# A change to a kernel

A Trainium2 kernel in raw Bass. Each change is traced through the code before it is run; then its result is given, and at the end why.

## The inputs

From the reference program:

~~~python
kernel_name = 'mk_hybrid_d1_jaxref_r4_891d67'
~~~

The reference program's inputs, by name, type and shape:

~~~text
L0_attn_a_x: float32 [8, 512, 256]
L0_attn_a_w_qkv: float32 [256, 3072]
L0_attn_a_w_out: float32 [1024, 256]
L0_attn_a_b_out: float32 [256]
L0_attn_b_w_aq: float32 [256, 8, 128]
L0_attn_b_w_ak: float32 [256, 8, 128]
L0_attn_b_w_av: float32 [256, 8, 128]
L0_attn_b_w_ao: float32 [8, 128, 256]
L0_ffn_norm_w: float32 [256]
L0_ffn_gate_w: float32 [8, 256]
L0_ffn_gate_b: float32 [8]
L0_ffn_mlp1_w: float32 [8, 512, 256]
L0_ffn_mlp1_b: float32 [8, 512]
L0_ffn_mlp2_w: float32 [8, 256, 256]
L0_ffn_mlp2_b: float32 [8, 256]
~~~

## The kernel

This version passes the check below. Parts that the changes do not touch are left out, as marked.

~~~python
from contextlib import ExitStack
from math import log2
import numpy as np
import concourse.bass as bass
from concourse import mybir
F32 = mybir.dt.float32
F32R = mybir.dt.float32r
I32 = mybir.dt.int32
U32 = mybir.dt.uint32
ALU = mybir.AluOpType
ACT = mybir.ActivationFunctionType
AX = mybir.AxisListType.X
NB, N, D = 8, 512, 256
TT = N // 128
NT = NB * TT
E, HID = 8, 256
NS = 2 * NT + E - 1
NSP = 72
WIDE = 1280
OFF = [0, 128, 384, 768]
PTO = [0, 512, 1024, 896]
LIMIT, ALPHA = 7.0, 1.702
C_ID, C_IOTA, C_TRI, C_P, C_TOK, C_I8 = 0, 128, 256, 384, 385, 417
C_N = 432
class Sem:
    def __init__(self, h, step):
        self.h, self.step, self.n = h, step, 0
    def tick(self):
        self.n += self.step
        return (self, self.n)
class Queue:
    def __init__(self):
        self.items, self.waited = [], {}
    def wait(self, *tokens):
        for t in tokens:
            if t is None:
                continue
            if isinstance(t, list):
                self.wait(*t)
                continue
            s, v = t
            if self.waited.get(id(s), 0) < v:
                self.waited[id(s)] = v
                self.items.append(lambda e, s=s, v=v: e.wait_ge(s.h, v))
    def go(self, fn, *tokens, sig=None):
        self.wait(*tokens)
        if sig is None:
            self.items.append(fn)
            return None
        t = sig.tick()
        self.items.append(lambda e: fn(e).then_inc(sig.h, sig.step))
        return t
    def play(self, e):
        for f in self.items:
            f(e)
def program(nc, T):
    ctx = ExitStack()
    PE, AC, DV, PO, SP = Queue(), Queue(), Queue(), Queue(), Queue()
    sems = {}
    def S(name, step=1):
        if name not in sems:
            sems[name] = Sem(ctx.enter_context(nc.semaphore(name)), step)
        return sems[name]
    def dma(dst, src, name, *tokens):
        return SP.go(lambda e: e.dma_start(dst, src), *tokens, sig=S(name, 16))
    def dram(name, shape):
        return nc.dram_tensor(name, shape, F32).ap()
    with ctx:
        def sb(name, shape, dt=F32, c=ctx):
            return c.enter_context(nc.sbuf_tensor(name, shape, dt))
        bank = [ctx.enter_context(nc.psum_tensor(f"bank{i}", [128, 512], F32)) for i in range(8)]
# ... lines 72 to 75 left out
        cst = sb("cst", [128, C_N])
# ... lines 77 to 83 left out
        base = nc.sbuf_base
# ... lines 85 to 91 left out
        WO = sb("WO", [128, 8, D])
# ... lines 93 to 99 left out
        idx = sb("idx", [128, NSP], I32)
# ... lines 101 to 107 left out
        def bias_rows():
            braw = stage[:, 0, 0:48]
            t = dma(braw, T["mlp_b"], "d_b0")
            t_bh = AC.go(lambda e: e.copy(bh[:], braw), t, sig=S("a_bh"))
            t_bl = DV.go(lambda e: e.tensor_tensor(bl[:], braw, bh[:].bitcast(F32), ALU.subtract), t_bh, t, sig=S("v_bl"))
            dma(bD[0].rearrange("(p n) -> p n", p=128), bh[:].bitcast(F32), "d_b1", t_bh)
            dma(bD[1].rearrange("(p n) -> p n", p=128), bl[:].bitcast(F32), "d_b1", t_bl)
        wsplit, t_raw, wo_free, t_gw = {}, {}, {}, []
        def load_raw(ph, last_proj):
            return [[dma(raw1[:, 4 * i:4 * i + 4], T["w1"][:, 4 * i:4 * i + 4], f"d_raw{ph}{i}", last_proj)
                     for i in range(2)], dma(raw2, T["w2"].rearrange("p x k n -> p (x k n)"), f"d_raw{ph}2", last_proj)]
# ... lines 119 to 121 left out
            def load(n):
                c, kc = parts[n]
                loaded.append(dma(slots[n % ns], T["qkv"][ph][:, kc, c * 512:(c + 1) * 512], f"d_st{ph}_{n % ns}",
                                  free[n % ns], extra))
# ... lines 126 to 140 left out
        def attention(ph, start, t_prev):
            A = ph == 0
            HU = 2 if A else 1
            KD = 64 if A else 128
            NU = NB * 8
            c = ExitStack()
            def b(name, shape, dt=F32):
                return sb(f"{name}_{ph}", shape, dt, c)
            with c:
                tab = b("tab", [128, 16, 512]) if A else b("tab", [128, 3, 512])
                NX = 2 if A else 3
                X = b("X", [128, NX, TT, D])
# ... lines 153 to 156 left out
                V = b("V", [128, 2, TT, 512])
                NP = 3 if A else 2
                P = b("P", [128, NP, WIDE])
                PT = b("PT", [128, 2, WIDE])
                OT = b("OT", [128, 8, 512])
# ... lines 162 to 209 left out
                B_Q, B_S, B_T, B_O, B_M = (0, 1), (2, 3), (4, 5), 6, 7
                cnt = {"s": 0, "t": 0}
                def tick(n=1):
                    while jobs and n:
                        n -= 1
                        if next(jobs[0], jobs) is jobs:
                            jobs.pop(0)
                def need(what, key):
                    while key not in what:
                        tick()
# ... lines 220 to 240 left out
                def gather_y(bt):
                    for t in range(TT):
                        g = bt * TT + t
                        for j in range(2):
                            t_yg[g] = PO.go(lambda e, t=t, j=j, g=g: e.indirect_dma_start(
                                yg[:, t, j, :], None, yD[0], bass.IndirectOffsetOnAxis(ap=dI[:, j, g:g + 1], axis=0)),
                                yg_free[t], t_prev, sig=S(f"d_yg{t}", 16))
                            yield
# ... lines 249 to 268 left out
                def pre(bt):
                    k = bt % NX
                    tn = yield from norm(0, lambda t: X[:, k, t], xn, t_x[bt], xn_used[0])
                    t_xpre[bt] = tn
                    if A:
                        for t in range(TT):
                            t_xpre[bt] = PO.go(lambda e, t=t: e.tensor_tensor(X[:, k, t], X[:, k, t], bout[:], ALU.add),
                                               tn, sig=S("p_xb"))
                    t_xn[bt] = tn
                def transpose4(src, kc, ready):
                    for t in range(TT):
                        tp = PE.go(lambda e, t=t: e.transpose(bank[B_M][:, t * 128:(t + 1) * 128],
                                                             src[:, t, kc * 128:(kc + 1) * 128], ident),
                                   ready, bank_free[B_M], sig=S("m_tr") if t == TT - 1 else None)
                    return tp
                def xpose(bt, kc):
                    need(t_xn, bt)
                    tp = transpose4(xn, kc, t_xn[bt])
                    if kc == 1:
                        xn_used[0] = tp
                    a = AC.go(lambda e: e.copy(xTh[:, kc], bank[B_M][:]), tp, xT_used[0], sig=S("a_xT"))
                    v = DV.go(lambda e: e.tensor_tensor(xTl[:, kc], bank[B_M][:], xTh[:, kc].bitcast(F32),
                                                        ALU.subtract), a, xT_used[0], sig=S("v_xT"))
                    bank_free[B_M] = [v]
                    t_xT[bt] = [a, v]
                def mm3(out, lh, ll, rh, rl, first, last, sig, *tok):
                    PE.go(lambda e: e.matmul(out, lh, rh, start=first, stop=False), *tok)
                    PE.go(lambda e: e.matmul(out, lh, rl, start=False, stop=False))
                    return PE.go(lambda e: e.matmul(out, ll, rh, start=False, stop=last), sig=sig if last else None)
                def proj_v(u, ts4):
                    bt, p = divmod(u, 8)
                    g = u // 4
                    vk = g % 2
                    c0 = 2048 + (p // 4) * 512
                    for t in ts4:
                        bk = bank[B_Q[t % 2]]
                        ts = slice(t * 128, (t + 1) * 128)
                        for kc in range(2):
# ... lines 307 to 312 left out
                        else:
                            a = AC.go(lambda e, t=t, bk=bk: e.copy(V[:, vk, t], bk[:]), tp, v_used.get(g - 2),
                                      sig=S("a_v"))
                        bank_free[B_Q[t % 2]] = [a]
                        t_v.setdefault(g, []).append(a)
                    xT_used[0] = tp
                def proj_qk(u, j, later=False):
                    bt, p = divmod(u, 8)
                    k = u % 2
                    H, L = ((Qh, Ql), (Kh, Kl))[j]
                    bk = bank[B_Q[j]]
                    c0 = j * 1024 + p * 128
                    for kc in range(2):
                        tp = mm3(bk[:], Wh[:, kc, c0:c0 + 128], Wl[:, kc, c0:c0 + 128], xTh[:, kc], xTl[:, kc],
                                 kc == 0, kc == 1, S("m_qk"), wsplit[(ph, 2 * j + p // 4)], t_xT[bt], bank_free[B_Q[j]])
                    xT_used[0] = tp
                    used = qk_used.get(u - 2)
                    t_q.setdefault(u, [])
                    if A:
                        a = AC.go(lambda e: e.copy(H[:, k], bk[:]), tp, used, sig=S("a_qk"))
                        def low():
                            v = DV.go(lambda e: e.tensor_tensor(L[:, k], bk[:], H[:, k].bitcast(F32), ALU.subtract), a,
                                      used, sig=S("v_qk"))
                            bank_free[B_Q[j]] = [v]
                            t_q[u].extend([a, v])
                        lows.append(low)
                        return
                    rj = rp[:, j]
                    def rope():
                        DV.go(lambda e: e.tensor_tensor(rj[:, 0], bk[:], tab[:, 1], ALU.mult), tp, rope_free[j],
                              sig=S("v_rp"))
                        DV.go(lambda e: e.tensor_tensor(rj[0:64, 1], bk[64:128, :], tab[64:128, 2], ALU.mult),
                              sig=S("v_rp"))
                        v = DV.go(lambda e: e.tensor_tensor(rj[64:128, 1], bk[0:64, :], tab[0:64, 2], ALU.mult),
                                  sig=S("v_rp"))
                        bank_free[B_Q[j]] = [v]
                        g = PO.go(lambda e: e.tensor_tensor(rf[:, j], rj[:, 0], rj[:, 1], ALU.add), v, rf_free[j],
                                  sig=S("p_rf"))
                        rope_free[j] = rope_done[j] = g
                    if j and later:
                        lows.append(rope)
                    else:
                        rope()
                def proj(u, early=lambda: None, later=False):
                    if u % 4 == 0:
                        early()
                        proj_v(u, range(TT))
                    proj_qk(u, 0)
                    tick()
                    if u % 4:
                        early()
                    proj_qk(u, 1, later)
                rope_done = [None, None]
                def rope_split(u):
                    k = u % 2
                    for j, (H, L) in enumerate(((Qh, Ql), (Kh, Kl))):
                        used = qk_used.get(u - 2)
                        a = AC.go(lambda e, H=H, j=j: e.copy(H[:, k], rf[:, j]), rope_done[j], used, sig=S("a_qk"))
                        l = PO.go(lambda e, H=H, L=L, j=j: e.tensor_tensor(
                            L[:, k], rf[:, j], H[:, k].bitcast(F32), ALU.subtract), a, used, sig=S("p_lo"))
                        rf_free[j] = [a, l]
                        t_q[u] += [a, l]
                rope_free, rf_free = [None, None], [None, None]
                def scores(h, between=()):
                    between = list(between)
                    u, hl = divmod(h, HU)
                    k = u % 2
                    r = slice(64 * hl, 64 * hl + 64) if A else slice(0, 128)
                    pb = h % NP
                    tb = tab[:, h % 16] if A else tab[:, 0]
                    for t in reversed(range(TT)):
                        s = B_S[cnt["s"] % 2]
                        cnt["s"] += 1
                        w = (t + 1) * 128
                        ts = slice(t * 128, w)
                        tp = mm3(bank[s][:, 0:w], Qh[r, k, ts], Ql[r, k, ts], Kh[r, k, 0:w], Kl[r, k, 0:w],
                                 True, True, S("m_s"), t_q[u], bank_free[s])
                        v = DV.go(lambda e, s=s, w=w, t=t: e.tensor_tensor_reduce(
                            out=P[:, pb, OFF[t]:OFF[t] + w], in0=bank[s][:, 0:w], in1=tb[:, 512 - w:512], scale=1.0,
                            scalar=-3e38, op0=ALU.add, op1=ALU.max, accum_out=mx[:, pb, t:t + 1]),
                            tp, t_tab[h % 16 // 4 if A else 0], p_used.get(h - NP), sig=S("v_mx"))
                        bank_free[s] = [v]
                        if lows and h > 1 and t == (1 if A else 3):
                            lows.pop(0)()
                        if between:
                            between.pop(0)()
                        tick()
                    qk_used[u] = tp
                    sc = 0.125 if A else 1.0 / 128
                    t_nm[h] = DV.go(lambda e: e.tensor_scalar(nm[:, pb], mx[:, pb], -sc, None, ALU.mult), v, sig=S("v_nm"))
                t_nm, lows = {}, []
                def exps(h):
                    pb = h % NP
                    sc = 0.125 if A else 1.0 / 128
                    for t in range(TT):
                        ps = P[:, pb, OFF[t]:OFF[t] + (t + 1) * 128]
                        a = AC.go(lambda e, ps=ps, t=t: e.activation(ps, ps, ACT.Exp, bias=nm[:, pb, t:t + 1], scale=sc,
                                                                     accum_out=rs[:, pb, t:t + 1]), t_nm[h], sig=S("a_exp"))
                    p_exp[h] = a
                def scale(h):
                    pb = h % NP
                    r = DV.go(lambda e: e.reciprocal(rc[:, pb], rs[:, pb]), p_exp[h], sig=S("v_rc"))
                    for t in range(TT):
                        ps = P[:, pb, OFF[t]:OFF[t] + (t + 1) * 128]
                        v = DV.go(lambda e, ps=ps, t=t: e.tensor_scalar(ps, ps, rc[:, pb, t:t + 1], None, ALU.mult),
                                  r, sig=S("v_sc"))
                    p_ready[h] = v
                def flip(h):
# ... lines 421 to 423 left out
                    def part(cs):
# ... lines 425 to 427 left out
                        for cc in cs:
                            for t in range(cc, TT):
                                lastone = cc == cs[-1] and t == TT - 1
                                tp = PE.go(lambda e, at=at, s=s, t=t, cc=cc: e.transpose(
                                    bank[s][:, at:at + 128], P[:, pb, OFF[t] + cc * 128:OFF[t] + cc * 128 + 128], ident),
                                    p_ready[h], bank_free[s], sig=S("m_t") if lastone else None)
                                at += 128
                        dst = PT[:, pt, PTO[cs[0]]:PTO[cs[0]] + at]
                        x = AC.go(lambda e: e.copy(dst, bank[s][:, 0:at]), tp, pt_used.get(h - 2), sig=S("a_pt"))
                        bank_free[s] = [x]
                        p_used[h] = tp
                        pt_ready[h].append(x)
                    return [lambda cs=cs: part(cs) for cs in ((0,), (1, 3), (2,))]
                def attend(u):
                    bt, p = divmod(u, 8)
                    g = u // 4
                    vk = g % 2
                    o = bank[B_O]
                    for cc in range(TT):
                        for hl in range(HU):
# ... lines 448 to 451 left out
                            lastone = cc == TT - 1 and hl == HU - 1
                            tp = PE.go(lambda e, out=out, cc=cc, col=col, h=h, w=w: e.matmul(
                                out, V[:, vk, cc, col:col + KD], PT[:, h % 2, PTO[cc]:PTO[cc] + w],
                                start=cc == 0, stop=cc == TT - 1), pt_ready[h], t_v[g], bank_free[B_O],
# ... lines 456 to 458 left out
                    if u % 4 == 3:
                        v_used[g] = tp
                    a = AC.go(lambda e: e.copy(OT[:, p], o[:]), tp, ot_used.get(bt - 1), sig=S("a_o"))
                    bank_free[B_O] = [a]
                    t_ot[(bt, p)] = a
                t_ot = {}
                t_x1 = {}
                def outproj(bt, half):
                    for t2 in range(2):
                        t = half * 2 + t2
                        for ch in range(8):
                            tp = PE.go(lambda e, t=t, t2=t2, ch=ch: e.matmul(
                                bank[B_M][:, t2 * 256:t2 * 256 + 256], OT[:, ch, t * 128:(t + 1) * 128], WO[:, ch],
                                start=ch == 0, stop=ch == 7), t_ot[(bt, ch)], t_wo, bank_free[B_M],
                                sig=S("m_y") if t2 == 1 and ch == 7 else None)
                    if half == 1:
                        ot_used[bt] = tp
                    add_x(bt, half, tp)
                def add_x(bt, half, tp):
                    k = bt % NX
                    v = DV.go(lambda e: e.tensor_tensor(X[:, k, 2 * half:2 * half + 2], bank[B_M][:].rearrange(
                        "p (t d) -> p t d", t=2), X[:, k, 2 * half:2 * half + 2], ALU.add), tp, t_xpre[bt], sig=S("v_x1"))
                    bank_free[B_M] = [v]
                    if half:
                        t_x1[bt] = v
                hold = {"hh": None, "xs": None, "xl": None, "hT": None, "lg": None}
                t_hh = {}
                def gate_norm(bt):
                    k = bt % NX
                    tn = yield from norm(1, lambda t: X[:, k, t], xl, t_x1[bt], (xn_used if A else xl_used)[0])
                    for t in range(TT):
                        ta = AC.go(lambda e, t=t: e.activation(xs[:, t], xl[:, t], ACT.Square,
                                                               accum_out=ss[:, t:t + 1]), tn, hold["xs"], sig=S("a_ss"))
                    tg = PO.go(lambda e: e.tensor_scalar(ves[:, 1], ss[:], 1.0 / D, float(np.finfo(np.float32).eps),
                                                         ALU.mult, ALU.add), ta, sig=S("p_v2"))
                    tg = PO.go(lambda e: e.tensor_tensor(r2[:], ves[:, 1], mhalf[:], ALU.pow), tg, sig=S("p_r2"))
                    for _ in range(6 if A else 3):
                        yield
                    yield
                    for t in range(TT):
                        th = DV.go(lambda e, t=t: e.scalar_tensor_tensor(hh[:, t], xl[:, t], r2[:, t:t + 1], nw[:],
                                                                         ALU.mult, ALU.mult), tg, hold["hh"], t_gw, sig=S("v_h"))
                        if t % 2:
                            yield
# ... lines 503 to 511 left out
                def gate_flip(bt, kc):
                    need(t_hh, bt)
                    tp = transpose4(hh, kc, t_hh[bt])
                    a = AC.go(lambda e: e.copy(hT[:, kc], bank[B_M][:]), tp, hold["hT"], sig=S("a_hT"))
                    bank_free[B_M] = [a]
                    t_hT[bt] = a
                    if kc == 1:
                        hold["hh"] = hold["hh"] + [tp]
                def gate_top(bt):
                    for t in range(TT):
                        for kc in range(2):
                            tp = PE.go(lambda e, t=t, kc=kc: e.matmul(
                                bank[B_M][:, t * E:(t + 1) * E], hT[:, kc, t * 128:(t + 1) * 128], gw[:, kc],
                                start=kc == 0, stop=kc == 1), t_hT[bt], t_gw, bank_free[B_M],
                                sig=S("m_lg") if t == TT - 1 and kc == 1 else None)
                    hold["hT"] = tp
                    v = DV.go(lambda e: e.tensor_tensor(lg[:], bank[B_M][:, 0:TT * E].rearrange("p (t k) -> p t k", k=E),
                                                        gb[:].rearrange("p (a k) -> p a k", a=1).broadcast_to(
                                                            [128, TT, E]), ALU.add), tp, t_gw, hold["lg"], sig=S("v_lg"))
                    bank_free[B_M] = [v]
                    jobs.insert(0, top(bt, v))
                def top(bt, v):
                    yield
                    for t in range(TT):
                        v1 = DV.go(lambda e, t=t: e.max(v8[:, t], lg[:, t]), v, sig=S("v_m8"))
                    yield
                    for t in range(TT):
                        v2 = DV.go(lambda e, t=t: e.max_index(i8[:, t], v8[:, t], lg[:, t]), v1, sig=S("v_i8"))
                    yield
                    v2 = DV.go(lambda e: e.tensor_copy(if8[:], i8[:]), v2, sig=S("v_if"))
                    v3 = DV.go(lambda e: e.tensor_tensor(dv[:], v8[:, :, 1], v8[:, :, 0], ALU.subtract), v1, sig=S("v_dv"))
                    g0 = bt * TT
                    io = cst[:, C_I8:C_I8 + E].rearrange("p (a k) -> p a k", a=1).broadcast_to([128, TT, E])
                    for j, M in enumerate((M1, M2)):
                        m = DV.go(lambda e, j=j, M=M: e.tensor_tensor(
                            M[:, g0:g0 + TT], io, if8[:, :, j:j + 1].broadcast_to([128, TT, E]), ALU.is_equal),
                            v2, sig=S("v_M"))
                    a = AC.go(lambda e: e.activation(dv[:], dv[:], ACT.Exp), v3, sig=S("a_ev"))
                    yield
                    yield
                    v4 = DV.go(lambda e: e.tensor_scalar(w1[:, g0:g0 + TT], dv[:], 1.0, None, ALU.add), a, sig=S("v_w"))
                    v5 = DV.go(lambda e: e.reciprocal(w1[:, g0:g0 + TT], w1[:, g0:g0 + TT]), v4, sig=S("v_w"))
                    v6 = DV.go(lambda e: e.tensor_tensor(w2[:, g0:g0 + TT], w1[:, g0:g0 + TT], dv[:], ALU.mult), v5,
                               sig=S("v_w"))
                    hold["lg"] = v6
                    t_M[bt] = m
                t_M = {}
                if not A:
                    jobs.append(gather_y(0))
                jobs.append(load_x(0))
                jobs.append(pre(0))
                xpose(0, 0)
                xpose(0, 1)
                if A:
                    for _ in range(6):
                        next(weights)
                proj(0)
                if not A:
                    rope_split(0)
                while lows:
                    lows.pop(0)()
                for h in range(HU):
                    scores(h)
                    exps(h)
                if A:
                    for _ in weights:
                        pass
                    bias_rows()
                proj(1)
                while lows:
                    lows.pop(0)()
                if A:
                    proj_qk(2, 0)
                if not A:
                    rope_split(1)
                for h in range(HU):
                    scale(h)
                PF = 2 if A else 3
                for u in range(NU):
                    bt, p = divmod(u, 8)
                    nx = bt + 1 < NB
                    if A and p == 2 and nx:
                        jobs.append(load_x(bt + 1))
                    if not A and bt >= 1:
                        if p == 0:
                            outproj(bt - 1, 0)
                        elif p == PF + 1:
                            gate_top(bt - 1)
                    for hl in range(HU):
                        h = u * HU + hl
                        n = h + HU
                        more = [lambda: xpose(bt + 1, 1)] if A and p == 5 and hl == 1 and nx else []
                        if n < NU * HU:
                            fl = flip(h)
                            scores(n, fl[:1] + more + fl[1:])
                        else:
                            for f in flip(h):
                                f()
                        if not A:
                            tick()
                            if u >= 1 and u + 2 < NU:
                                rope_split(u + 2)
                        if n < NU * HU:
                            exps(n)
                        if A and HU <= n - 1 < NU * HU:
                            scale(n - 1)
                        if A and u % 4 == 2 and u + 2 < NU:
                            proj_v(u + 2, (2 * hl, 2 * hl + 1))
                        if A and u + 2 + hl < NU:
                            proj_qk(u + 2 + hl, 1 - hl)
                        if A and p == 5 and hl == 0 and nx:
                            xpose(bt + 1, 0)
                        if A and p == 0 and bt >= 1:
                            outproj(bt - 1, hl)
                        if A and p == PF and bt >= 1 and hl == 0:
                            gate_flip(bt - 1, 0)
                    if not A and p == 0 and bt >= 1:
                        outproj(bt - 1, 1)
                    if p == 0 and bt >= 1:
                        jobs.insert(0, gate_norm(bt - 1))
                    if not A and u == 0:
                        jobs += [gather_y(1), load_x(1), pre(1)]
                    if not A and bt >= 1 and p == PF:
                        gate_flip(bt - 1, 0)
                    if u == 0 and not A:
                        proj(2)
                        rope_split(2)
                    early = (lambda: scale(n)) if not A and n < NU * HU else (lambda: None)
                    if A:
                        pass
                    elif u + 3 < NU:
                        proj(u + 3, early)
                    else:
                        early()
# ... lines 646 to 650 left out
                    if A and p == 2 and nx:
                        jobs.append(pre(bt + 1))
                    if not A and p == 4 and nx:
                        xpose(bt + 1, 0)
                    if u == (NU - 3 if A else NU - 4):
                        t_raw[ph] = load_raw(ph, xT_used[0])
                    if A:
                        tick()
                    attend(u)
                    tick()
                    if not A and p == 4 and nx:
                        xpose(bt + 1, 1)
                    if not A and p == 5 and bt + 2 < NB:
                        jobs += [gather_y(bt + 2), load_x(bt + 2), pre(bt + 2)]
                bt = NB - 1
                outproj(bt, 0)
                outproj(bt, 1)
                jobs.append(gate_norm(bt))
                gate_flip(bt, 0)
                gate_flip(bt, 1)
                gate_top(bt)
                need(t_M, bt)
                t_M = t_M[bt]
            ends = [S(n) for n in sems if n[0] in "mavpd"]
            return [(s, s.n) for s in ends if s.n], t_M
        def experts(ph, t_end, t_M, last):
            c = ExitStack()
            def b(name, shape, dt=F32):
                return sb(f"{name}f_{ph}", shape, dt, c)
            with c:
                W1h = b("W1h", [128, E, 2, 512], F32R)
                W1l = b("W1l", [128, E, 2, 512], F32R)
                W2 = b("W2", [128, E, 2, D])
                BR = b("BR", [2, E * 768], F32R)
                on2 = b("on2", [2, 128], F32R)
                Ms = b("Ms", [128, NT, E])
                Tt = b("Tt", [128, NT, E])
                inc = b("inc", [128, NT, E])
                tmp = b("tmp", [128, NT, E])
                tm2 = b("tm2", [128, NT, E])
                one = b("one", [128, NT])
                n8 = b("n8", [128, 4, E])
                ni = b("ni", [128, E], I32)
                dF = b("dF", [128, 2, NT])
                ia = b("ia", [128, 2, NT], I32)
                fa = b("fa", [128, 2, NT])
                fb = b("fb", [128, 2, NT])
                ob = b("ob", [128, 4, 128], F32R)
                oa = b("oa", [128, 4, NSP], F32R)
                se = b("se", [1, NSP, E])
                ef = b("ef", [1, NSP])
                G = b("G", [128, 4, D])
                XTh = b("XTh", [128, 2, 2, 128], F32R)
                XTl = b("XTl", [128, 2, 2, 128], F32R)
                gl = b("gl", [128, 2, HID])
                li = b("li", [128, 2, HID])
                sg = b("sg", [128, 2, HID])
                ac = b("ac", [128, 2, HID])
                AT = b("AT", [128, 2, 2, 128])
                Y = b("Y", [128, 2, D])
                for q in (PE, AC, DV, PO, SP):
                    q.wait(t_end)
                v = DV.go(lambda e: e.tensor_tensor(Ms[:], M1[:], M2[:], ALU.add), t_M, sig=S("r_v"))
                flat = Ms[:].rearrange("p t k -> p (t k)")
                ones = b("ones", [128, 128])
                vo = DV.go(lambda e: e.memset(ones[:], 1.0), sig=S("r_v"))
                von = DV.go(lambda e: e.memset(one[:], 1.0), sig=S("r_v"))
                PE.go(lambda e: e.matmul(bank[0][:, 0:256], cst[:, C_TRI:C_TRI + 128], flat, start=True, stop=True), v, vo)
                t_rk = PE.go(lambda e: e.matmul(bank[1][:, 0:256], ones[:], flat, start=True, stop=True), sig=S("r_m"))
                v = DV.go(lambda e: e.tensor_copy(Tt[:].rearrange("p t k -> p (t k)"), bank[1][:, 0:256]), t_rk, sig=S("r_v"))
                for k in range(E):
                    vs = DV.go(lambda e, k=k: e.tensor_tensor_scan(inc[:, :, k], one[:], Tt[:, :, k], 0.0,
                                                                  ALU.mult, ALU.add), v, von, sig=S("r_v"))
                v1 = DV.go(lambda e: e.tensor_scalar(n8[:, 0], inc[:, NT - 1], 127.0, None, ALU.add), vs, sig=S("r_v"))
                v1 = DV.go(lambda e: e.tensor_copy(ni[:], n8[:, 0]), v1, sig=S("r_v"))
                v1 = DV.go(lambda e: e.tensor_single_scalar(ni[:], ni[:], 7, ALU.arith_shift_right), v1, sig=S("r_v"))
                v1 = DV.go(lambda e: e.tensor_copy(n8[:, 1], ni[:]), v1, sig=S("r_v"))
                v1 = DV.go(lambda e: e.tensor_tensor_scan(n8[:, 2], one[:, 0:E], n8[:, 1], 0.0, ALU.mult, ALU.add), v1,
                           sig=S("r_v"))
                t_inc = v1
                v1 = DV.go(lambda e: e.tensor_tensor(n8[:, 3], n8[:, 2], n8[:, 1], ALU.subtract), v1, sig=S("r_v"))
                v1 = DV.go(lambda e: e.tensor_scalar(n8[:, 3], n8[:, 3], 128.0, None, ALU.mult), v1, sig=S("r_v"))
                v2 = DV.go(lambda e: e.tensor_tensor(tmp[:], inc[:], Tt[:], ALU.subtract), vs, sig=S("r_v"))
                v2 = DV.go(lambda e: e.tensor_tensor(tmp[:].rearrange("p t k -> p (t k)"), bank[0][:, 0:256],
                                                     tmp[:].rearrange("p t k -> p (t k)"), ALU.add), v2, sig=S("r_v"))
                v2 = DV.go(lambda e: e.tensor_tensor(tmp[:], tmp[:], n8[:, 3:4].broadcast_to([128, NT, E]), ALU.add),
                           v2, v1, sig=S("r_v"))
                for j, M in enumerate((M1, M2)):
                    v3 = DV.go(lambda e, M=M: e.tensor_tensor(tm2[:], M[:], tmp[:], ALU.mult), v2, sig=S("r_v"))
                    v2 = DV.go(lambda e, j=j: e.reduce_sum(dF[:, j], tm2[:], AX), v3, sig=S("r_v"))
                v2 = DV.go(lambda e: e.tensor_copy(dI[:], dF[:]), v2, sig=S("r_v"))
                t_dI = v2
                v2 = DV.go(lambda e: e.tensor_single_scalar(ia[:], dI[:], 7, ALU.arith_shift_right), v2, sig=S("r_v"))
                v2 = DV.go(lambda e: e.tensor_copy(fa[:], ia[:]), v2, sig=S("r_v"))
                v2 = DV.go(lambda e: e.scalar_tensor_tensor(fb[:], fa[:], -128.0, dF[:], ALU.mult, ALU.add), v2, sig=S("r_v"))
                v4 = DV.go(lambda e: e.tensor_tensor(
                    se[:], cst[0:1, C_IOTA:C_IOTA + NSP].rearrange("p (s a) -> p s a", a=1).broadcast_to([1, NSP, E]),
                    n8[0:1, 2:3, :].broadcast_to([1, NSP, E]), ALU.is_ge), t_inc, sig=S("r_v"))
                v4 = DV.go(lambda e: e.reduce_sum(ef[:], se[:], AX), v4, sig=S("r_v"))
                v4 = DV.go(lambda e: e.tensor_scalar(ef[:], ef[:], float(E - 1), None, ALU.min), v4, sig=S("r_v"))
                t_et = DV.go(lambda e: e.tensor_copy(etab[:], ef[:]), v4, sig=S("r_v"))
                ob_free = [None] * 4
                for g in range(2 * NT):
                    t, j = divmod(g, 2)
                    k = g % 4
                    x = DV.go(lambda e, k=k, t=t, j=j: e.tensor_scalar(ob[:, k], cst[:, C_IOTA:C_IOTA + 128],
                                                                       fb[:, j, t:t + 1], None, ALU.is_equal),
                              v2, ob_free[k], sig=S("r_ob"))
                    y = DV.go(lambda e, k=k, t=t, j=j: e.tensor_scalar(
                        oa[:, k], cst[:, C_IOTA:C_IOTA + NSP], fa[:, j, t:t + 1], cst[:, C_TOK + t:C_TOK + t + 1],
                        ALU.is_equal, ALU.mult), v2, ob_free[k], sig=S("r_oa"))
                    ob_free[k] = PE.go(lambda e, k=k, g=g: e.matmul(bank[2][:, 0:NSP], ob[:, k], oa[:, k],
                                                                    start=g == 0, stop=g == 2 * NT - 1), x, y, sig=S("r_id"))
                t_idx = DV.go(lambda e: e.tensor_copy(idx[:], bank[2][:, 0:NSP]), ob_free[k], sig=S("r_v"))
                tbr = dma(BR[:].bitcast(F32), bD, "d_BR")
                von2 = DV.go(lambda e: e.tensor_copy(on2[:], ones[0:2, :]), vo, sig=S("r_v"))
                raw, raw_w2 = t_raw[ph]
                tw = []
                for k in range(E):
                    W1f = [w[:, k].rearrange("p a b -> p (a b)") for w in (W1h, W1l)]
                    a = AC.go(lambda e, k=k, W1f=W1f: e.copy(W1f[0], raw1[:, k]), raw[k // 4], sig=S("a_w1"))
                    g = PO.go(lambda e, k=k, W1f=W1f: e.tensor_tensor(W1f[1], raw1[:, k], W1f[0].bitcast(F32),
                                                                    ALU.subtract), a, raw[k // 4], sig=S("p_w1"))
                    tw = [a, g]
                tw2 = dma(W2[:].rearrange("p x k n -> p (x k n)"), raw2, "d_w2", raw_w2)
                more = iter(()) if last else split_weights(1, [stage[:, i] for i in range(2)], [t_end, t_end], [tw, tw2])
                g_free, t_g = {}, {}
                xt_free, t_xt = {}, {}
                gl_free, t_ac = {}, {}
                at_free, y_free = {}, {}
                bf = {i: [t_idx] for i in range(8)}
                B1, BX, BA, BY = (0, 1), (2, 3), (4, 5), (6, 7)
                y_out = yD[ph].rearrange("(s p) d -> s p d", p=128)
                t_yd = []
                def gather(a):
                    t_g[a] = PO.go(lambda e: e.indirect_dma_start(G[:, a % 4], None, hD[ph], bass.IndirectOffsetOnAxis(
                        ap=idx[:, a:a + 1], axis=0)), t_idx, g_free.get(a - 4), sig=S(f"d_g{a % 4}", 16))
                def flip_x(a):
                    k = a % 2
                    bk = bank[BX[k]]
                    for kc in range(2):
                        tp = PE.go(lambda e, kc=kc: e.transpose(bk[:, kc * 128:(kc + 1) * 128],
                                                               G[:, a % 4, kc * 128:(kc + 1) * 128], ident),
                                   t_g[a], bf[BX[k]], sig=S("f_x") if kc else None)
                    g_free[a] = tp
                    src = bk[:, 0:256].rearrange("p (a b) -> p a b", a=2)
                    x = AC.go(lambda e: e.copy(XTh[:, k], src), tp, xt_free.get(a - 2), sig=S("a_fx"))
                    y = DV.go(lambda e: e.tensor_tensor(XTl[:, k], src, XTh[:, k].bitcast(F32), ALU.subtract), x,
                              xt_free.get(a - 2), sig=S("v_fx"))
                    bf[BX[k]] = [y]
                    t_xt[a] = [x, y]
                def up(a):
                    k = a % 2
                    bk = bank[B1[k]]
                    PE.wait(t_et, tw, tbr, von2, t_xt[a], bf[B1[k]])
                    def f(e):
                        r = e.value_load(etab[0:1, a:a + 1], min_val=0, max_val=E - 1)
                        ex = bass.ds(r, 1)
                        bias = BR[:, 0:E * 512].rearrange("q (x n) -> q x n", x=E)
                        e.matmul(bk[:], on2[:], bias[:, ex].rearrange("q x n -> q (x n)"), start=True, stop=False)
                        for kc in range(2):
                            wh = W1h[:, ex, kc].rearrange("p x n -> p (x n)")
                            wl = W1l[:, ex, kc].rearrange("p x n -> p (x n)")
                            e.matmul(bk[:], XTh[:, k, kc], wh, start=False, stop=False)
                            e.matmul(bk[:], XTh[:, k, kc], wl, start=False, stop=False)
                            i = e.matmul(bk[:], XTl[:, k, kc], wh, start=False, stop=kc == 1)
                        return i
                    tp = PE.go(f, sig=S("f_up"))
                    xt_free[a] = tp
                    g = DV.go(lambda e: e.tensor_scalar(gl[:, k], bk[:, 0:HID], LIMIT, None, ALU.min), tp, gl_free.get(a - 2),
                              sig=S("v_gl"))
                    s = AC.go(lambda e: e.activation(sg[:, k], gl[:, k], ACT.Sigmoid, scale=ALPHA), g, gl_free.get(a - 2),
                              sig=S("a_sg"))
                    l = DV.go(lambda e: e.tensor_scalar(li[:, k], bk[:, HID:2 * HID], LIMIT, -LIMIT, ALU.min, ALU.max), tp,
                              gl_free.get(a - 2), sig=S("v_li"))
                    bf[B1[k]] = [l]
                    m = DV.go(lambda e: e.scalar_tensor_tensor(li[:, k], li[:, k], 1.0, gl[:, k], ALU.add, ALU.mult), l, g,
                              sig=S("v_lg2"))
                    m = DV.go(lambda e: e.tensor_tensor(ac[:, k], li[:, k], sg[:, k], ALU.mult), m, s, at_free.get(a - 2),
                              sig=S("v_ac"))
                    gl_free[a] = m
                    t_ac[a] = m
                t_at = {}
                def flip_a(a):
                    k = a % 2
                    bk = bank[BA[k]]
                    for kc in range(2):
                        tp = PE.go(lambda e, kc=kc: e.transpose(bk[:, kc * 128:(kc + 1) * 128],
                                                               ac[:, k, kc * 128:(kc + 1) * 128], ident),
                                   t_ac[a], bf[BA[k]], sig=S("f_a") if kc else None)
                    at_free[a] = tp
                    src = bk[:, 0:256].rearrange("p (a b) -> p a b", a=2)
                    x = AC.go(lambda e: e.copy(AT[:, k], src), tp, t_dn.get(a - 2), sig=S("a_at"))
                    bf[BA[k]] = [x]
                    t_at[a] = x
                t_dn = {}
                def down(a):
                    k = a % 2
                    bk = bank[BY[k]]
                    PE.wait(tw2, t_at[a], bf[BY[k]])
                    def f(e):
                        r = e.value_load(etab[0:1, a:a + 1], min_val=0, max_val=E - 1)
                        ex = bass.ds(r, 1)
                        bias = BR[:, E * 512:E * 768].rearrange("q (x n) -> q x n", x=E)
                        e.matmul(bk[:, 0:D], on2[:], bias[:, ex].rearrange("q x n -> q (x n)"), start=True, stop=False)
                        for kc in range(2):
                            i = e.matmul(bk[:, 0:D], AT[:, k, kc], W2[:, ex, kc].rearrange("p x n -> p (x n)"),
                                         start=False, stop=kc == 1)
                        return i
                    tp = PE.go(f, sig=S("f_dn"))
                    t_dn[a] = tp
                    x = AC.go(lambda e: e.copy(Y[:, k], bk[:, 0:D]), tp, y_free.get(a - 2), sig=S("a_y"))
                    bf[BY[k]] = [x]
                    y_free[a] = dma(y_out[a], Y[:, k], f"d_y{k}", x)
# ... lines 865 to 871 left out
                for a in range(NS):
                    flip_a(a)
                    if a % 4 == 3:
                        next(more, None)
                    if a == 52 and not last:
                        wo_free[0] = dma(WO[:], T["wo"][1], "d_wo1")
                    if a + 3 < NS:
# ... lines 879 to 885 left out
                if last:
# ... lines 887 to 890 left out
                    outv = T["out"].rearrange("b (t p) d -> (b t) p d", p=128)
                    for g in range(NT):
                        s = g % 4
                        tx = dma(xr[:, s], prev[g], f"d_xr{s}", o_free[s])
# ... lines 895 to 898 left out
                        x = DV.go(lambda e, s=s, g=g: e.scalar_tensor_tensor(
                            xr[:, s], yg[:, s, 0], w1[:, g:g + 1], xr[:, s], ALU.mult, ALU.add), tx, ty, sig=S("v_fin"))
                        x = DV.go(lambda e, s=s, g=g: e.scalar_tensor_tensor(
                            xr[:, s], yg[:, s, 1], w2[:, g:g + 1], xr[:, s], ALU.mult, ALU.add), x, sig=S("v_fin"))
                        o_free[s] = AC.go(lambda e, s=s, g=g: e.dma_start(outv[g], xr[:, s]), x, sig=S(f"d_out{s}", 16))
                    SP.wait(o_free)
                    AC.wait(o_free)
            ends = [(s, s.n) for n, s in sems.items() if s.n]
            return ends, t_yd
# ... lines 908 to 913 left out
        def _(e):
            SP.play(e)
        @block.scalar
        def _(e):
            AC.play(e)
        @block.vector
        def _(e):
            DV.play(e)
        @block.gpsimd
        def _(e):
            PO.play(e)
        @block.tensor
        def _(e):
            PE.play(e)
def constants():
    f = np.float32
    cst = np.zeros((128, C_N), f)
    p = np.arange(128)
    cst[:, C_ID:C_ID + 128] = np.eye(128)
    cst[:, C_IOTA:C_IOTA + 128] = p[None, :]
    cst[:, C_TRI:C_TRI + 128] = p[:, None] < p[None, :]
    cst[:, C_P] = p
    cst[:, C_TOK:C_TOK + NT] = np.arange(NT)[None, :] * 128 + p[:, None]
    cst[:, C_I8:C_I8 + 8] = np.arange(8)[None, :]
    start = 2 ** (-2 ** (-(log2(16) - 3)))
    slopes = np.array([start * start ** i for i in range(16)], f)
# ... lines 940 to 951 left out
    rope[:, 2] = np.concatenate([sin, -sin])
    return {"c_cst": cst, "c_alibi": np.ascontiguousarray(alibi.transpose(1, 0, 2)), "c_rope": rope}
def kernel(**inputs):
    import numpy as _np
# ... lines 956 to 959 left out
    def rows(w):
        k = w.shape[0] // 128
        return _np.ascontiguousarray(w.reshape(k, 128, -1).transpose(1, 0, 2))
# ... lines 963 to 980 left out
    for name, a in arrays.items():
        a = _np.ascontiguousarray(a)
        feed[f"in_{name}"] = a
        t[name] = nc.dram_tensor(f"in_{name}", a.shape, _mybir.dt.from_np(a.dtype), kind="ExternalInput").ap()
    t["out"] = nc.dram_tensor("out_0", (NB, N, D), F32, kind="ExternalOutput").ap()
# ... lines 986 to 992 left out
~~~

## The check

Each version is built for the chip and then run in the instruction-level simulator with its race detector on. The run must end, and the outputs must be finite and agree with the reference within bounds. A version can fail by a data race, a semaphore race, a deadlock, NaN or inf, wrong values, a read of memory that it has not written, or a refusal by the build. The simulator fills memory that was never written with NaN and refuses most reads of bytes that still belong to an earlier tile. The race detector takes semaphore waits and drains, with what follows from them, as order. Queue order serves between TensorE's matmuls and transposes, except in the row-tile case below; on another engine it does not order a compute instruction's write after an earlier compute instruction's read, whatever the distance. It also counts as data races, when nothing orders them, two engines on one PSUM bank and 32-partition quadrant, reads included; two matmuls from different row tiles of one tiling mode into one bank and quadrant; and two Pool instructions in which different Q7 cores both read or both write the same 16 partitions, the cores being counted from each operand's start partition. A wait on an engine's compute instruction covers its earlier compute instructions. Most reads of SBUF or PSUM bytes last written under another tensor's name are refused, padding included.

## Change 1, to the kernel above

~~~diff
--- before.py
+++ after.py
@@ -570,6 +570,9 @@
                     rope_split(0)
                 while lows:
                     lows.pop(0)()
+                proj(1)
+                while lows:
+                    lows.pop(0)()
                 for h in range(HU):
                     scores(h)
                     exps(h)
@@ -577,12 +580,8 @@
                     for _ in weights:
                         pass
                     bias_rows()
-                proj(1)
-                while lows:
-                    lows.pop(0)()
-                if A:
                     proj_qk(2, 0)
-                if not A:
+                else:
                     rope_split(1)
                 for h in range(HU):
                     scale(h)
@@ -695,11 +694,14 @@
                 ia = b("ia", [128, 2, NT], I32)
                 fa = b("fa", [128, 2, NT])
                 fb = b("fb", [128, 2, NT])
-                ob = b("ob", [128, 4, 128], F32R)
-                oa = b("oa", [128, 4, NSP], F32R)
+                nf = b("nf", [128, 2, NT])
+                ntok = b("ntok", [128, NT])
+                ob = b("ob", [128, 6, 128], F32R)
+                oa = b("oa", [128, 6, NSP], F32R)
                 se = b("se", [1, NSP, E])
                 ef = b("ef", [1, NSP])
                 G = b("G", [128, 4, D])
+                ab = G[:].rearrange("p s (h n) -> p (s h) n", n=128)
                 XTh = b("XTh", [128, 2, 2, 128], F32R)
                 XTl = b("XTl", [128, 2, 2, 128], F32R)
                 gl = b("gl", [128, 2, HID])
@@ -714,6 +716,8 @@
                 flat = Ms[:].rearrange("p t k -> p (t k)")
                 ones = b("ones", [128, 128])
                 vo = DV.go(lambda e: e.memset(ones[:], 1.0), sig=S("r_v"))
+                t_nt = DV.go(lambda e: e.tensor_scalar(ntok[:], cst[:, C_TOK:C_TOK + NT], -1.0, None, ALU.mult),
+                             sig=S("r_v"))
                 von = DV.go(lambda e: e.memset(one[:], 1.0), sig=S("r_v"))
                 PE.go(lambda e: e.matmul(bank[0][:, 0:256], cst[:, C_TRI:C_TRI + 128], flat, start=True, stop=True), v, vo)
                 t_rk = PE.go(lambda e: e.matmul(bank[1][:, 0:256], ones[:], flat, start=True, stop=True), sig=S("r_m"))
@@ -743,25 +747,37 @@
                 v2 = DV.go(lambda e: e.tensor_single_scalar(ia[:], dI[:], 7, ALU.arith_shift_right), v2, sig=S("r_v"))
                 v2 = DV.go(lambda e: e.tensor_copy(fa[:], ia[:]), v2, sig=S("r_v"))
                 v2 = DV.go(lambda e: e.scalar_tensor_tensor(fb[:], fa[:], -128.0, dF[:], ALU.mult, ALU.add), v2, sig=S("r_v"))
+                t_fb = DV.go(lambda e: e.tensor_scalar(nf[:], fb[:], -1.0, None, ALU.mult), v2, sig=S("r_v"))
+                ob_free = [None] * 6
+                tokc = [cst[:, C_TOK + t:C_TOK + t + 1] for t in range(NT)]
+                for g in range(2 * NT):
+                    t, j = divmod(g, 2)
+                    k = g % 6
+                    if g % 3:
+                        x = AC.go(lambda e, k=k, t=t, j=j: e.activation(ab[:, k], cst[:, C_IOTA:C_IOTA + 128], ACT.Abs,
+                                                                        bias=nf[:, j, t:t + 1]), t_fb, ob_free[k],
+                                  sig=S("r_ab"))
+                        x = AC.go(lambda e, k=k, t=t: e.activation(ob[:, k], ab[:, k], ACT.Relu, scale=ntok[:, t:t + 1],
+                                                                   bias=tokc[t]), x, t_nt, ob_free[k], sig=S("r_oc"))
+                        y = DV.go(lambda e, k=k, t=t, j=j: e.tensor_scalar(
+                            oa[:, k], cst[:, C_IOTA:C_IOTA + NSP], fa[:, j, t:t + 1], None, ALU.is_equal), v2, ob_free[k],
+                            sig=S("r_oa"))
+                    else:
+                        x = DV.go(lambda e, k=k, t=t, j=j: e.tensor_scalar(ob[:, k], cst[:, C_IOTA:C_IOTA + 128],
+                                                                           fb[:, j, t:t + 1], None, ALU.is_equal),
+                                  v2, ob_free[k], sig=S("r_ob"))
+                        y = DV.go(lambda e, k=k, t=t, j=j: e.tensor_scalar(
+                            oa[:, k], cst[:, C_IOTA:C_IOTA + NSP], fa[:, j, t:t + 1], tokc[t], ALU.is_equal, ALU.mult),
+                            v2, ob_free[k], sig=S("r_oa"))
+                    ob_free[k] = PE.go(lambda e, k=k, g=g: e.matmul(bank[2][:, 0:NSP], ob[:, k], oa[:, k],
+                                                                    start=g == 0, stop=g == 2 * NT - 1), x, y, sig=S("r_id"))
+                t_idx = DV.go(lambda e: e.tensor_copy(idx[:], bank[2][:, 0:NSP]), ob_free[k], sig=S("r_v"))
                 v4 = DV.go(lambda e: e.tensor_tensor(
                     se[:], cst[0:1, C_IOTA:C_IOTA + NSP].rearrange("p (s a) -> p s a", a=1).broadcast_to([1, NSP, E]),
                     n8[0:1, 2:3, :].broadcast_to([1, NSP, E]), ALU.is_ge), t_inc, sig=S("r_v"))
                 v4 = DV.go(lambda e: e.reduce_sum(ef[:], se[:], AX), v4, sig=S("r_v"))
                 v4 = DV.go(lambda e: e.tensor_scalar(ef[:], ef[:], float(E - 1), None, ALU.min), v4, sig=S("r_v"))
                 t_et = DV.go(lambda e: e.tensor_copy(etab[:], ef[:]), v4, sig=S("r_v"))
-                ob_free = [None] * 4
-                for g in range(2 * NT):
-                    t, j = divmod(g, 2)
-                    k = g % 4
-                    x = DV.go(lambda e, k=k, t=t, j=j: e.tensor_scalar(ob[:, k], cst[:, C_IOTA:C_IOTA + 128],
-                                                                       fb[:, j, t:t + 1], None, ALU.is_equal),
-                              v2, ob_free[k], sig=S("r_ob"))
-                    y = DV.go(lambda e, k=k, t=t, j=j: e.tensor_scalar(
-                        oa[:, k], cst[:, C_IOTA:C_IOTA + NSP], fa[:, j, t:t + 1], cst[:, C_TOK + t:C_TOK + t + 1],
-                        ALU.is_equal, ALU.mult), v2, ob_free[k], sig=S("r_oa"))
-                    ob_free[k] = PE.go(lambda e, k=k, g=g: e.matmul(bank[2][:, 0:NSP], ob[:, k], oa[:, k],
-                                                                    start=g == 0, stop=g == 2 * NT - 1), x, y, sig=S("r_id"))
-                t_idx = DV.go(lambda e: e.tensor_copy(idx[:], bank[2][:, 0:NSP]), ob_free[k], sig=S("r_v"))
                 tbr = dma(BR[:].bitcast(F32), bD, "d_BR")
                 von2 = DV.go(lambda e: e.tensor_copy(on2[:], ones[0:2, :]), vo, sig=S("r_v"))
                 raw, raw_w2 = t_raw[ph]
~~~

### Trace

1. The hunks, in order.
 - Prologue of `attention`: `proj(1)` and a `lows` drain move ahead of `scores(h)`/`exps(h)`. This touches Q/K slot 1, banks 0 and 1, and `m_qk`, `a_qk`, `v_qk`, `v_rp`, `p_rf`.
 - After the scores: `proj_qk(2, 0)` joins the A branch and `rope_split(1)` becomes its `else`.
 - `experts` buffers: new `nf` [128,2,32] and `ntok` [128,32]; `ob` and `oa` go from 4 to 6 slots; `ab` is a view of `G`.
 - A DV instruction fills `ntok` (`t_nt`).
 - The index loop moves ahead of the `se`/`ef`/`etab` block, gains `nf` (`t_fb`), and sends trips with `g % 3 != 0` to ScalarE under new semaphores `r_ab` and `r_oc`. Bank 2 still accumulates.
 - The old loop is removed.

2. Are the weights for `proj(1)` split in phase A when only the loop's six `next(weights)` have followed the first? For u=1, p=1, so `wsplit[(ph, 2 * j + p // 4)]` asks for (0,0) and (0,2). `proj(0)` asks for those keys too. Columns are 128..255 and 1152..1279, in the same 512-wide chunks. `u % 4` is 1, so `proj_v` is not called. The weights left to split are other column chunks. Closed.

3. Banks 0 and 1 in phase A. `proj(0)` puts two `low` closures in `lows`. `while lows: lows.pop(0)()` runs both, and each sets `bank_free[B_Q[j]] = [v]`. Only then does `proj(1)` issue matmuls, which wait on those tokens. Its ScalarE copies write slot `k = 1`, first use, with `qk_used.get(-1)` None. Slot 1 of the same tensors has no earlier reader or writer, so it needs no further wait. The second drain empties its lows before `scores(0)`. `proj_qk(2, 0)` still comes after the scores, so `qk_used[0]` exists for slot 0 and its low stays in `lows` for a later drain, as before.

4. Phase 1: is `rf`, a single slot per j, overwritten before unit 0 has been split from it? `rope_split(0)` was called first and set `rf_free[j] = [a, l]`. In `proj(1)` the Pool add waits on `v, rf_free[j]`; the DV multiplies wait on `rope_free[j]`. `rope_split(1)` then reads `rope_done[j]` of unit 1, and `t_q[1]` is created by `setdefault` before `t_q[u] += [a, l]`. `scores(1)` comes after it; `proj(2)` comes later still, with `rf_free` of unit 1 set. No overwrite.

5. Could the new queue orders close a cycle? PE: `proj(1)`, then `scores(0)`. `proj(1)` waits on the lows (or ropes) of `proj(0)`, on `t_xT[0]` and on wsplit tokens; none depends on scores. On DV, ScalarE and Pool the `proj(1)` work likewise depends only on earlier work. No cycle.

6. Space. Growth is 256 + 128 + 1024 + 576 = 1984 bytes per partition. The expert tensors printed sum to 140,224 before, so 142,208 after. Does attention already need as much in its scope? In phase 0: tab 32768, X 8192, V 16384, P 15360, PT 10240, OT 16384, Q/K high and low four times 4096 going by their use. That is 115,712, and xn, xl, xs, xTh, xTl, hh and hT at 4096 each by use make 144,384. Some of those declarations are left out, and so are the `last` lines, so the total cannot be fully formed. The printed evidence puts the grown scope below the attention scope, with no refusal shown.

7. New operands. `ab = G[:].rearrange("p s (h n) -> p (s h) n", n=128)`: strides 256 and 128 merge into one step of 128, giving [128, 8, 128]; k up to 5 lies in G slots 0 to 2. ScalarE reads and writes SBUF, with [128,1] fp32 pointer scale and bias, which the Trainium skill (ScalarE: Activation LUTs) allows; that page also lists relu and abs as filler in every set, with a 1-ULP budget. Output to F32R from ScalarE is already how `bh` and `XTh` are made.

8. First reads. `nf` is written whole from `fb` after `v2`, and ScalarE waits `t_fb`. `ntok` is written whole from `cst`, and the Relu waits `t_nt`. `ab[:, k]` is written by the Abs before the Relu reads it, with `x` waited. `tokc[t]` is in `cst`. `oa` waits `v2`, which still names the `fb` instruction and so covers `fa`. No unwritten read.

9. Loop by hand.
 - g=0: k=0, DV writes `ob[0]` and `oa[0]`; matmul with start True.
 - g=1: k=1, t=0, j=1, ScalarE Abs into `ab[1]`, Relu into `ob[1]`; DV one-hot into `oa[1]`.
 - g=7: k=1, and the Abs waits `ob_free[1]`, the matmul of g=1. That matmul waited on the Relu of g=1, so the Relu's read of `ab[1]` is done too. The Relu and `oa` carry the same token.
 - g=32: 32 % 3 = 2, k=2, ScalarE again. Since 3 divides 6, slots 0 and 3 are always DV's and the other four ScalarE's, so `ob` has one writer per slot.
 - g=63: k=3, DV, stop True. `t_idx` waits `ob_free[3]`, the last matmul.

10. Does the gather into `G` race with `ab`? The last ScalarE trip is g=62. PE waited for its `r_oc` before matmul 62, and `t_idx` waits for matmul 63 on `r_id`, whose count includes 62. `gather` waits `t_idx` before writing `G`. Ordered through Relu, matmul 62, matmul 63, copy, Pool. The name is `G` throughout.

11. Values. `ab` = |iota − fb|, an integer d. The Relu forms tok − tok·d. At d=0 it is tok; at d≥1 it is ≤0, so 0. Largest product 4095·127 = 520,065, below 2^24, exact in fp32. tok=0 gives 0 everywhere, and the wanted contribution is also 0. Does F32R lose bits of tok now that it sits in `ob`? 4095 takes 12 significant bits, and the old code rounded the same values into F32R `oa`. The stationary side also takes F32R values elsewhere (`XTh`). Each idx element receives one nonzero product at most, so the sum is unchanged. Trips with `g % 3 == 0` put tok in `oa` and 1 in `ob`, and the product is the same.

12. Moved `etab` block. `t_et` now follows `t_idx` in `r_v` counts. `go` ticks in DV queue order, so tokens stay consistent. `up` waits `t_et` explicitly before `value_load`, and `se` waits `t_inc`. ScalarE's wait on `t_fb` precedes its W1 copies; DV's path to `t_fb` needs only `t_rk` from PE, which needs nothing of ScalarE. In the loop, ScalarE waits on PE at g−6, always earlier. `r_ab` and `r_oc` have one incrementing engine each, and phase 1 continues their counts; `ends` of `experts(0)` includes both.

13. Weighing. No printed line gives a race, cycle, unwritten read or wrong number. The riskiest new access is `ab` lying in `G`; `t_idx` in `gather` closes it. What remains is the 1984 bytes against a total that is partly out of view, and the F32R token values moving to the stationary operand. The forecast is a pass.

Verdict before the run: it passes the check (chance of passing: 88 in 100).

### Result

The version passed the check.

## Why change 1 passed

A near version was refused by the build:

~~~text
AssertionError: ran out of SBUF while allocating tensor ATf_0 (dt.float32[128, 2, 2, 128]); need 2048B, have 672B (base=228672, top=229344)
  line 923, in program: t_end, t_yd = experts(0, t_end, t_M, False)
  line 709, in experts: AT = b("AT", [128, 2, 2, 128])
  line 676, in b: return sb(f"{name}f_{ph}", shape, dt, c)
  line 70, in sb: return c.enter_context(nc.sbuf_tensor(name, shape, dt))
~~~

From that version to this one:

~~~diff
--- before.py
+++ after.py
@@ -569,4 +569,6 @@
                 if not A:
                     rope_split(0)
+                while lows:
+                    lows.pop(0)()
                 proj(1)
                 while lows:
@@ -695,10 +697,10 @@
                 nf = b("nf", [128, 2, NT])
                 ntok = b("ntok", [128, NT])
-                ab = b("ab", [128, 8, 128])
-                ob = b("ob", [128, 8, 128], F32R)
-                oa = b("oa", [128, 8, NSP], F32R)
+                ob = b("ob", [128, 6, 128], F32R)
+                oa = b("oa", [128, 6, NSP], F32R)
                 se = b("se", [1, NSP, E])
                 ef = b("ef", [1, NSP])
                 G = b("G", [128, 4, D])
+                ab = G[:].rearrange("p s (h n) -> p (s h) n", n=128)
                 XTh = b("XTh", [128, 2, 2, 128], F32R)
                 XTl = b("XTl", [128, 2, 2, 128], F32R)
@@ -747,9 +749,9 @@
                 v2 = DV.go(lambda e: e.scalar_tensor_tensor(fb[:], fa[:], -128.0, dF[:], ALU.mult, ALU.add), v2, sig=S("r_v"))
                 t_fb = DV.go(lambda e: e.tensor_scalar(nf[:], fb[:], -1.0, None, ALU.mult), v2, sig=S("r_v"))
-                ob_free, t_oa = [None] * 8, None
+                ob_free = [None] * 6
                 tokc = [cst[:, C_TOK + t:C_TOK + t + 1] for t in range(NT)]
                 for g in range(2 * NT):
                     t, j = divmod(g, 2)
-                    k = g % 8
+                    k = g % 6
                     if g % 3:
                         x = AC.go(lambda e, k=k, t=t, j=j: e.activation(ab[:, k], cst[:, C_IOTA:C_IOTA + 128], ACT.Abs,
~~~

The easiest break was space, since `experts` fills nearly all of SBUF. The rule comes from the message: a tensor must fit below `top=229344`.

In the near version `ab`, `ob` and `oa` had eight slots each: 4096 + 4096 + 2304 = 10496 bytes. `AT` was refused at base 228672, with 672 bytes left for its 2048. `AT`, `Y` and `ones` would have ended at 228672 + 2048 + 2048 + 512 = 233280.

The passing version declares `ob` and `oa` with six slots, 4800 bytes, and takes `ab` from `G`. That is 5696 bytes less, so those tensors end at 227584, with 1760 free. By the same sum (not run), six slots with a separate `ab` would end at 230656 and miss by 1312. The line `ab = G[:].rearrange("p s (h n) -> p (s h) n", n=128)` decides it.

The sharing is safe because each Relu read of `ab` precedes a matmul that waits for it. `t_idx` waits for the last matmul, and `gather` waits for `t_idx` before writing `G`.

The added `while lows:` drain guards something else. It sets `bank_free` from the deferred reads of banks 0 and 1 before `proj(1)` overwrites them. The near version lacked it, but stopped in the build, so its effect is not run.

The trace in hindsight. Steps 9 and 10 closed the shared `G`, and step 3 closed the early `proj(1)`. Step 6 is the weak one: its 144,384 bytes for attention cannot stand beside the near message. The expert tensors end at 227584 and sum to 142,208, so their scope opens at 85376, which leaves 143,968 bytes below the top. If attention opens at the same address, as the printed code suggests, its count is at least 416 too high. The term `(xn_used if A else xl_used)[0]` suggests that `xl` shares `xn` in phase 0, and without that 4096 the sum is 140,288, below the grown 142,208. So the claim that the grown scope lies below the attention scope is not supported. The recount of the remaining numbers agrees: growth 1984 bytes, printed expert tensors 140,224 before and 142,208 after, largest product 520,065.

Step 6 rested partly on left-out declarations and on a comparison with the attention scope, which is no limit by itself. The near message gives the real limit, and by it phase 0 keeps 1760 bytes after `ones`. The result settles that doubt, the unseen `last` declarations included, and the doubt about F32R token values in `ob` within the check's bounds. The simulator pass leaves their precision on a chip open.

To carry over. When a change adds slots or scratch to a nearly full SBUF scope, add up the bytes to the last tensor. When scratch is a view of a later buffer, follow the last scratch read through the waits to that buffer's first real write.
